# A change to a kernel

A Trainium2 kernel in Tile for eight cores. Each change is traced through the code before it is run; then its result is given, and at the end why.

## The inputs

From the reference program:

~~~python
kernel_name = 'mk_sandwich_d1_jaxref_r4_ddfb4d'
~~~

The reference program's inputs, by name, type and shape, before any split over the cores:

~~~text
L0_attn_hidden_states: bfloat16 [16, 512, 256]
L0_attn_ln_gamma: bfloat16 [256]
L0_attn_ln_beta: bfloat16 [256]
L0_attn_W_qkv: bfloat16 [768, 256]
L0_attn_b_qkv: bfloat16 [768]
L0_attn_W_out: bfloat16 [256, 256]
L0_attn_b_out: bfloat16 [256]
L0_ffn_router_kernel_DE: bfloat16 [256, 8]
L0_ffn_kernel_gating_EDF: bfloat16 [8, 256, 512]
L0_ffn_kernel_up_EDF: bfloat16 [8, 256, 512]
L0_ffn_kernel_down_EFD: bfloat16 [8, 512, 256]
~~~

## The kernel

This version passes the check below.

~~~python
from contextlib import ExitStack
import concourse.bass as bass
from concourse import mybir
from concourse.masks import make_identity, make_upper_triangular
F = mybir.ActivationFunctionType
A = mybir.AluOpType
BF = mybir.dt.bfloat16
F32 = mybir.dt.float32
I32 = mybir.dt.int32
X = mybir.AxisListType.X
ET = mybir.EngineType
PSUM = bass.MemoryType.PSUM
CAP = 128
SLOTS = 8 * CAP
EPS = 1e-5
WARM = 10
QKV = 12
SAFE = 310.0
def input_shard_spec():
    return {"L0_attn_hidden_states": (("core_a", "core_b", "hbm"), None, None)}
def rsqrt(nc, pool, v, n, name):
    y = pool.tile([128, n], F32, name=name + "_y")
    t = pool.tile([128, n], F32, name=name + "_t")
    nc.vector.tensor_scalar(y[:].bitcast(I32), v.bitcast(I32), -0.5, float(0x5F3759DF), A.mult, A.add)
    for _ in range(2):
        nc.vector.tensor_tensor(t[:], y[:], y[:], A.mult)
        nc.vector.scalar_tensor_tensor(t[:], t[:], -0.5, v, A.mult, A.mult)
        nc.vector.scalar_tensor_tensor(y[:], t[:], 1.5, y[:], A.add, A.mult)
    return y
U = "step of a chain on one engine"
L = "the next step is a long one"
def wait(n, brief=(), least=1):
    for k in range(1, n + 1):
        yield
        if k >= least and brief and brief[0]:
            return
def weave(streams):
    left = [[iter(s), n, 0] for s, n in streams]
    while left:
        one = min(left, key=lambda z: (z[2] + 1) / z[1])
        try:
            next(one[0])
            one[2] += 1
        except StopIteration:
            left.remove(one)
def kernel(tc, ins, outs):
    nc = tc.nc
    x_in = ins["L0_attn_hidden_states"]
    out = outs[0]
    with ExitStack() as es:
        cst = es.enter_context(tc.tile_pool(name="cst", bufs=1))
        wk = es.enter_context(tc.tile_pool(name="wk", bufs=2))
        pp = es.enter_context(tc.tile_pool(name="pp", bufs=1, space=PSUM))
        def ps(tag, bufs, shape, dt=F32):
            return pp.tile(shape, dt, tag=tag, bufs=bufs, name=tag)
        def rot(shape, dt=F32):
            n = 1
            for k in shape[1:]:
                n *= k
            w = 1024 if dt == F32 else 2048
            whole = ps("s", 3, [128, w], dt)
            t = whole[:, 0:n]
            if len(shape) == 3:
                t = t.rearrange("p (a b) -> p a b", a=shape[1])
            elif len(shape) == 4:
                t = t.rearrange("p (a b c) -> p a b c", a=shape[1], b=shape[2])
            return t
        sbig = rot
        ctp = lambda shape, dt=F32: ps("ct", 1, shape, dt)
        yp = lambda shape, dt=F32: ps("y", 1, shape, dt)
        start = ExitStack()
        start.enter_context(tc.manual_schedule(engines={ET.PE, ET.Activation, ET.DVE}))
        x = cst.tile([128, 8, 256], BF, name="x")
        xf = x_in.rearrange("b s h -> (b s) h").rearrange("(i p j) h -> p i j h", p=128, j=2)
        wq = cst.tile([128, 6, 256], BF, name="wq")
        wqv = ins["L0_attn_W_qkv"].rearrange("(t p) h -> p t h", p=128)
        nc.sync.dma_start(out=x[:, 0:4, :].rearrange("p (i j) h -> p i j h", j=2), in_=xf[:, 0:2])
        nc.scalar.dma_start(out=wq[:], in_=wqv)
        nc.sync.dma_start(out=x[:, 4:8, :].rearrange("p (i j) h -> p i j h", j=2), in_=xf[:, 2:4])
        idb = cst.tile([128, 128], BF, name="idb")
        make_identity(nc, idb[:])
        io = cst.tile([128, 1], I32, name="io")
        nc.gpsimd.iota(io[:], pattern=[[0, 1]], base=0, channel_multiplier=1)
        idf = cst.tile([128, 128], F32, name="idf")
        make_identity(nc, idf[:])
        ones = cst.tile([1, 128], BF, name="ones")
        nc.gpsimd.memset(ones[:], 1.0)
        gb = cst.tile([128, 2, 2], BF, name="gb")
        bqp = cst.tile([128, 8], BF, name="bqp")
        bv = cst.tile([128, 2], BF, name="bv")
        rt = cst.tile([128, 2, 8], BF, name="rt")
        bo = cst.tile([1, 256], BF, name="bo")
        nc.vector.memset(bqp[:], 0.0)
        bqv = ins["L0_attn_b_qkv"]
        with nc.allow_non_contiguous_dma(reason="small vectors"):
            nc.scalar.dma_start(out=gb[:, 0, :], in_=ins["L0_attn_ln_gamma"].rearrange("(c p) -> p c", p=128))
            nc.scalar.dma_start(out=gb[:, 1, :], in_=ins["L0_attn_ln_beta"].rearrange("(c p) -> p c", p=128))
            for g in range(4):
                nc.sync.dma_start(
                    out=bqp[32 * g : 32 * g + 16, :],
                    in_=bqv[0:512].rearrange("(t g d) -> g d t", g=4, d=16)[g],
                )
            nc.gpsimd.dma_start(out=bv[:], in_=bqv[512:768].rearrange("(c p) -> p c", p=128))
            nc.gpsimd.dma_start(out=rt[:], in_=ins["L0_ffn_router_kernel_DE"].rearrange("(c p) e -> p c e", p=128))
        nc.gpsimd.dma_start(out=bo[:], in_=ins["L0_attn_b_out"][None, :])
        wo = cst.tile([128, 2, 256], BF, name="wo")
        nc.sync.dma_start(out=wo[:], in_=ins["L0_attn_W_out"].rearrange("(t p) h -> p t h", p=128))
        wg = cst.tile([128, 8, 2, 512], BF, name="wg")
        wu = cst.tile([128, 8, 2, 512], BF, name="wu")
        wd = cst.tile([128, 8, 4, 256], BF, name="wd")
        for e in range(8):
            nc.sync.dma_start(out=wg[:, e], in_=ins["L0_ffn_kernel_gating_EDF"][e].rearrange("(c p) f -> p c f", p=128))
            nc.sync.dma_start(out=wu[:, e], in_=ins["L0_ffn_kernel_up_EDF"][e].rearrange("(c p) f -> p c f", p=128))
            nc.sync.dma_start(out=wd[:, e], in_=ins["L0_ffn_kernel_down_EFD"][e].rearrange("(c p) f -> p c f", p=128))
        io2 = cst.tile([128, 1], I32, name="io2")
        nc.vector.tensor_single_scalar(io2[:], io[:], 31, A.bitwise_and)
        bko = cst.tile([128, 1], F32, name="bko")
        nc.vector.tensor_scalar(bko[:], io2[:], 16.0, None, A.is_equal)
        grp = cst.tile([128, 1], I32, name="grp")
        nc.vector.tensor_single_scalar(grp[:], io[:], 5, A.arith_shift_right)
        low = cst.tile([128, 1], F32, name="low")
        nc.vector.tensor_scalar(low[:], io2[:], 16.0, None, A.is_lt)
        sel = cst.tile([128, 32], BF, name="sel")
        nc.vector.memset(sel[:], 0.0)
        for g in range(4):
            nc.vector.tensor_scalar(sel[:, g : g + 1], grp[:], float(g), low[:, 0:1], A.is_equal, A.mult)
        half = cst.tile([128, 1], F32, name="half")
        nc.gpsimd.memset(half[:], -0.5)
        zero = cst.tile([128, 256], BF, name="zero")
        nc.gpsimd.memset(zero[:], 0.0)
        upper = cst.tile([128, 128], BF, name="upper")
        make_upper_triangular(nc, upper[:], 1.0, diag=False)
        onesq = cst.tile([128, 128], BF, name="onesq")
        nc.gpsimd.memset(onesq[:], 1.0)
        iot8 = cst.tile([128, 8], F32, name="iot8")
        nc.gpsimd.iota(iot8[:], pattern=[[1, 8]], base=0, channel_multiplier=0, allow_small_or_imprecise_dtypes=True)
        iotm = cst.tile([128, 128], BF, name="iotm")
        nc.gpsimd.iota(iotm[:], pattern=[[1, 128]], base=-256, channel_multiplier=0, allow_small_or_imprecise_dtypes=True)
        ebase = cst.tile([128, 2, 8], BF, name="ebase")
        for q in range(2):
            nc.gpsimd.tensor_scalar_mul(ebase[:, q, :], iot8[:], CAP / 128)
        inb = cst.tile([128, 4], F32, name="inb")
        for g in range(4):
            nc.vector.tensor_scalar(inb[:, g : g + 1], grp[:], float(g), None, A.is_equal)
        gbf = cst.tile([128, 2, 2], F32, name="gbf")
        nc.gpsimd.tensor_copy(gbf[:], gb[:])
        bqf = cst.tile([128, 8], F32, name="bqf")
        nc.gpsimd.tensor_copy(bqf[:], bqp[:])
        rtf = cst.tile([128, 2, 8], F32, name="rtf")
        nc.gpsimd.tensor_copy(rtf[:], rt[:])
        nc.gpsimd.tensor_scalar(bqf[:, 4:8], bqf[:, 4:8], bko[:, 0:1], None, A.add)
        wT = cst.tile([128, 2, 8, 4, 32], BF, name="wT")
        nc.vector.memset(wT[:, :, :, :, 16:32], 0.0)
        wvT = cst.tile([128, 2, 256], BF, name="wvT")
        woT = cst.tile([128, 2, 256], BF, name="woT")
        QM = [cst.tile([128, 4, 4, 512], BF, name=f"QM{b}") for b in range(2)]
        KT = cst.tile([128, 4, 1024], BF, name="KT")
        va = cst.tile([128, 8, 16, 32], BF, name="va")
        nc.gpsimd.memset(va[:, :, :, 17:32], 0.0)
        nc.gpsimd.memset(va[:, :, :, 16:17], 1.0)
        for c in range(2):
            p = sbig([128, 6, 128], BF)
            for o in range(6):
                nc.tensor.transpose(p[:, o, :], wq[:, o, 128 * c : 128 * c + 128], idb[:])
            nc.scalar.activation(
                wT[:, c, :, :, 0:16],
                p[:, 0:4, :].rearrange("p o (t g s) -> p (o t) g s", g=4, s=16),
                F.Copy,
            )
            nc.scalar.activation(wvT[:, c, :].rearrange("p (o s) -> p o s", o=2), p[:, 4:6, :], F.Copy)
        warm = ctp([128, 512])
        for _ in range(WARM):
            nc.tensor.matmul(warm[:], wT[:, 0, 0].rearrange("p g s -> p (g s)"), wT[:, 0, 0:4].rearrange("p t g s -> p (t g s)"), start=True, stop=True)
        st = cst.tile([128, 8, 6], F32, name="st")
        mv = cst.tile([128, 8, 2], F32, name="mv")
        xn = cst.tile([128, 8, 256], BF, name="xn")
        xa = cst.tile([128, 8, 256], F32, name="xa")
        xnT = cst.tile([128, 2, 1024], BF, name="xnT")
        btot = cst.tile([128, 256], F32, name="btot")
        flags = cst.tile([1, 8], I32, name="flags")
        qk2 = cst.tile([1, 2], F32, name="qk2")
        xs = [nc.dram_tensor(f"xs{i}", [SLOTS, 256], BF).ap() for i in range(4)]
        yd = [nc.dram_tensor(f"yd{i}", [SLOTS, 256], BF).ap() for i in range(3)]
        for i in range(4):
            nc.sync.dma_start(
                out=xs[i].rearrange("(s p) d -> p s d", p=128), in_=zero[:].unsqueeze(1).to_broadcast([128, SLOTS // 128, 256])
            )
        nrs = cst.tile([128, 8], F32, name="nrs")
        def ln1(b):
            t0 = 4 * b
            for t in range(t0, t0 + 4):
                nc.vector.bn_stats(st[:, t, :], x[:, t, :])
            for t in range(t0, t0 + 4):
                nc.vector.bn_aggr(mv[:, t, :], st[:, t, :])
            ve = cst.tile([128, 4], F32, name=f"ve{b}")
            nc.vector.tensor_scalar(ve[:], mv[:, t0 : t0 + 4, 1], 1.0 + EPS, EPS * EPS, A.mult, A.add)
            r12 = rsqrt(nc, cst, ve[:], 4, f"r12{b}")
            for i in range(4):
                t = t0 + i
                nc.vector.tensor_scalar(xn[:, t, :], x[:, t, :], mv[:, t, 0:1], r12[:, i : i + 1], A.subtract, A.mult)
        def xa_of(b):
            v1 = cst.tile([128, 4], F32, name=f"v1{b}")
            nc.vector.tensor_scalar_add(v1[:], mv[:, 4 * b : 4 * b + 4, 1], EPS)
            r1 = rsqrt(nc, cst, v1[:], 4, f"r1{b}")
            for i in range(4):
                t = 4 * b + i
                nc.gpsimd.tensor_scalar(xa[:, t, :], x[:, t, :], mv[:, t, 0:1], r1[:, i : i + 1], A.subtract, A.mult)
                nc.gpsimd.tensor_tensor(xa[:, t, :], xa[:, t, :], btot[:], A.add)
        def qkv(b):
            sl = slice(512 * b, 512 * b + 512)
            for c in range(2):
                p = rot([128, 512], BF)
                for t in range(4):
                    nc.tensor.transpose(p[:, 128 * t : 128 * t + 128], xn[:, 4 * b + t, 128 * c : 128 * c + 128], idb[:])
                nc.scalar.activation(
                    xnT[:, c, sl], p[:], F.Identity, bias=gbf[:, 1, c : c + 1], scale=gbf[:, 0, c : c + 1]
                )
            yield
            mm = wk.tile([128, 2], F32, name="mm")
            late = []
            now_ = 512 if b else 256
            qs = wk.tile([128, 2, SLOTS], BF, name="xT", bufs=2)[:].rearrange("p c (t q) -> p (c t) q", t=2)
            for k in range(2):
                nqk = yp([128, 512])
                for t in range(4):
                    p = rot([128, 512])
                    for c in range(2):
                        nc.tensor.matmul(
                            p[:], wT[:, c, 4 * k + t].rearrange("p g s -> p (g s)"), xnT[:, c, sl], start=(c == 0), stop=(c == 1)
                        )
                    if len(late) == 2:
                        late.pop(0)()
                    sq = wk.tile([128, 512], BF, name=("sq", "qt")[t % 2])
                    bias = bqf[:, 4 * k + t : 4 * k + t + 1]
                    if k == 0:
                        nc.scalar.activation(qs[:, t, :], p[:], F.Identity, bias=bias)
                        for g in range(4):
                            nc.vector.tensor_scalar_mul(QM[b][:, t, g, 0:now_], qs[:, t, 0:now_], inb[:, g : g + 1])
                        (nc.vector, nc.gpsimd)[b == 0].tensor_tensor(sq[:], qs[:, t, :], qs[:, t, :], A.mult)
                    else:
                        nc.vector.tensor_scalar_add(KT[:, t, sl], p[:], bias)
                        nc.scalar.activation(sq[:], p[:], F.Square, bias=bias)
                    def norm(t=t, k=k, sq=sq, nqk=nqk):
                        nc.tensor.matmul(nqk[32 * t : 32 * t + 32, :], sel[:], sq[:], start=True, stop=True, tile_position=(0, 32 * t))
                        if t == 3:
                            nc.vector.tensor_reduce(mm[:, k : k + 1], nqk[:], X, A.max)
                    late.append(norm)
                    yield
            for kp in range(2):
                p = rot([128, 2, 256])
                for j in range(2):
                    kt = 2 * kp + j
                    for c in range(2):
                        nc.tensor.matmul(
                            p[:, j, :], xnT[:, c, 512 * b + 128 * kt : 512 * b + 128 * kt + 128], wvT[:, c, :],
                            start=(c == 0), stop=(c == 1), skip_group_check=True,
                        )
                if late:
                    late.pop(0)()
                nc.scalar.activation(
                    va[:, 4 * b + 2 * kp : 4 * b + 2 * kp + 2, :, 0:16], p[:].rearrange("p j (h d) -> p j h d", d=16), F.Copy
                )
                yield
            nc.vector.tensor_tensor(mm[:, 0:1], mm[:, 0:1], mm[:, 1:2], A.mult)
            pm = rot([128, 128])
            nc.tensor.transpose(pm[0:1, :], mm[:, 0:1], idf[:])
            nc.vector.tensor_reduce(qk2[:, b : b + 1], pm[0:1, :], X, A.max)
            nc.vector.tensor_scalar(flags[:, b : b + 1], qk2[:, b : b + 1], qk2[:, 0:1], SAFE * SAFE, A.max, A.is_gt)
            yield
            if b == 0:
                for t in range(4):
                    for g in range(4):
                        nc.vector.tensor_scalar_mul(QM[b][:, t, g, 256:512], qs[:, t, 256:512], inb[:, g : g + 1])
        def guard(flag, parts):
            unsafe = nc.values_load(
                flags[0:1, flag : flag + 1], engines=[ET.PE, ET.DVE, ET.Activation, ET.Pool, ET.SP], min_val=0, max_val=1
            )
            with tc.If(unsafe > 0):
                nm = wk.tile([128, 4, 128], BF, name="nm", bufs=1)
                nc.vector.memset(nm[:], 0.0)
                for b, qa, qb in parts:
                    with tc.For_i(0, 4) as t, tc.For_i(qa, qb, 128) as q0:
                        kt = KT[:, bass.ds(t, 1), 512 * b : 512 * b + 512].rearrange("p a k -> p (a k)")
                        for h in range(2):
                            for g in range(2):
                                p = (ctp, yp)[g]([128, 512])
                                qm = QM[b][:, bass.ds(t, 1), 2 * h + g, bass.ds(q0, 128)].rearrange("p a q -> p (a q)")
                                nc.tensor.matmul(p[:], qm, kt, start=True, stop=True)
                                col = 32 * (2 * h + g) + 16
                                nc.vector.tensor_reduce(nm[:, 2 * h + g, col : col + 1], p[:], X, A.max, negate=True)
                        pt = ctp([128, 4, 128], BF)
                        for g in range(4):
                            nc.tensor.transpose(pt[:, g, :], nm[:, g, :], idb[:])
                        qm = QM[b][:, bass.ds(t, 1), :, bass.ds(q0, 128)].rearrange("p a g q -> p (a g) q")
                        nc.vector.tensor_tensor(qm, qm, pt[:], A.add)
        x1 = xa
        res = xn
        st8 = {}
        blocks = [(0, 0), (0, 256), (1, 0), (1, 256)]
        def ptile():
            return wk.tile([128, 1024], BF, name="pt", bufs=6)
        def tiles(i):
            b, q0 = blocks[i]
            return slice(4 * b + q0 // 128, 4 * b + q0 // 128 + 2)
        def attn(i):
            (b, q0), nq = blocks[i], 256
            kk = 256 // nq
            hh = 512 // nq
            cts = wk.tile([128, 4, 256], BF, name="cts", bufs=1)[:, :, 0:nq]
            pend = []
            ct = None
            def av(t):
                for kc in range(4):
                    for g in range(4):
                        nc.tensor.matmul(
                            ct[32 * g : 32 * g + 32, t % 2, :],
                            va[:, 4 * b + kc, 4 * t + g, :],
                            pend[kc // kk][:, kc % kk, g, :],
                            start=(kc == 0 and t % 2 == 0),
                            stop=(kc == 3),
                            skip_group_check=True,
                            tile_position=(0, 32 * g),
                        )
                del pend[: 4 // kk]
                if t % 2 == 1:
                    nc.vector.tensor_copy(cts[:, t - 1 : t + 1, :], ct[:])
            for t in range(4):
                for kp in range(4 // kk):
                    s = sbig([128, kk, 4, nq])
                    for kc in range(kk):
                        k0 = 512 * b + 128 * (kp * kk + kc)
                        for h in range(4 // hh):
                            r = slice(hh * h, hh * h + hh)
                            nc.tensor.matmul(
                                s[:, kc, r, :], KT[:, t, k0 : k0 + 128], QM[b][:, t, r, q0 : q0 + nq], start=True, stop=True
                            )
                    pt = ptile()[:].rearrange("p (k g q) -> p k g q", k=kk, g=4)
                    nc.scalar.activation(pt, s, F.Exp, scale=0.25)
                    pend.append(pt)
                    if kp == (1 if kk == 1 else 0) and t > 0:
                        if t % 2 == 1:
                            ct = ctp([128, 2, nq])
                        av(t - 1)
                    yield
            av(3)
            st8[i] = cts
        def rsqrt_g(v, n, name):
            y = wk.tile([128, n], F32, name=name + "_y")
            t = wk.tile([128, n], F32, name=name + "_t")
            nc.vector.tensor_scalar(y[:].bitcast(I32), v.bitcast(I32), -0.5, float(0x5F3759DF), A.mult, A.add)
            yield U
            for _ in range(2):
                nc.vector.tensor_tensor(t[:], y[:], y[:], A.mult)
                yield U
                nc.vector.scalar_tensor_tensor(t[:], t[:], -0.5, v, A.mult, A.mult)
                yield U
                nc.vector.scalar_tensor_tensor(y[:], t[:], 1.5, y[:], A.add, A.mult)
                yield U
            return y
        def stats(src, nm, nt, power=False):
            m = wk.tile([128, 2, 2], F32, name=nm + "m")
            s6 = wk.tile([128, 2, 6], F32, name=nm + "s")
            for q in range(nt):
                nc.vector.bn_stats(s6[:, q, :], src[:, q, :])
            yield U
            for q in range(nt):
                nc.vector.bn_aggr(m[:, q, :], s6[:, q, :])
            v = wk.tile([128, nt], F32, name=nm + f"v{nt}")
            yield U
            nc.vector.tensor_scalar_add(v[:], m[:, 0:nt, 1], EPS)
            yield U
            if power:
                r = wk.tile([128, nt], F32, name=nm + "r")
                nc.gpsimd.tensor_tensor(r[:], v[:], half[:].to_broadcast([128, nt]), A.pow)
                yield U
            else:
                r = yield from rsqrt_g(v[:], nt, nm + f"r{nt}")
            return m, r
        def post(i):
            nq, nt, tl = 256, 2, tiles(i)
            cts = st8.pop(i)
            ctx = wk.tile([128, 2, 16, 16], BF, name="ctx", bufs=1)[:, 0:nt]
            p = rot([128, nt, 16, 32], BF)
            for q in range(nt):
                for t in range(4):
                    nc.tensor.transpose(
                        p[:, q, 4 * t : 4 * t + 4, :].rearrange("p h d -> p (h d)"), cts[:, t, 128 * q : 128 * q + 128], idb[:]
                    )
            rc = wk.tile([128, 2, 16], F32, name="rc", bufs=1)[:, 0:nt]
            nc.vector.reciprocal(rc, p[:, :, :, 16])
            yield U
            nc.vector.tensor_tensor(ctx, p[:, :, :, 0:16], rc.unsqueeze(3).to_broadcast([128, nt, 16, 16]), A.mult)
            yield from wait(2, past)
            p = rot([128, 2, nt, 128], BF)
            for c in range(2):
                for q in range(nt):
                    nc.tensor.transpose(p[:, c, q, :], ctx[:, q, 8 * c : 8 * c + 8, :].rearrange("p h d -> p (h d)"), idb[:])
            cT = wk.tile([128, 2, 2, 128], BF, name="cT", bufs=1)[:, :, 0:nt]
            nc.vector.tensor_copy(cT, p)
            yield from wait(2, past)
            po = rot([128, nt, 256])
            for q in range(nt):
                for c in range(2):
                    nc.tensor.matmul(po[:, q, :], cT[:, c, q, :], woT[:, c, :], start=(c == 0), stop=(c == 1), skip_group_check=True)
            tt_ = wk.tile([128, 2, 256], F32, name="tt_", bufs=1)[:, 0:nt]
            x1b = x1[:, tl, :]
            nc.vector.tensor_tensor(tt_, po, x1b, A.add)
            yield
            m, r = yield from stats(tt_, "la", nt)
            for q in range(nt):
                nc.vector.tensor_scalar(tt_[:, q, :], tt_[:, q, :], m[:, q, 0:1], r[:, q : q + 1], A.subtract, A.mult)
            yield L
            nc.vector.tensor_tensor(x1b, tt_, x[:, tl, :], A.add)
            yield L
            m, r = yield from stats(x1b, "lb", nt)
            xb = gr[i]["xb"][:]
            for q in range(nt):
                nc.gpsimd.tensor_scalar(xb[:, q, :], x1b[:, q, :], m[:, q, 0:1], r[:, q : q + 1], A.subtract, A.mult)
            yield from wait(5, past)
            p = rot([128, 2, nq])
            for q in range(nt):
                for c in range(2):
                    nc.tensor.transpose(p[:, c, 128 * q : 128 * q + 128], x1b[:, q, 128 * c : 128 * c + 128], idf[:])
            xTf = wk.tile([128, 2, 256], F32, name="xTf", bufs=1)[:, :, 0:nq]
            nc.vector.tensor_copy(xTf, p)
            yield from wait(2, past, 2)
            pl = rot([128, nt, 8])
            for q in range(nt):
                for c in range(2):
                    nc.tensor.matmul(
                        pl[:, q, :], xTf[:, c, 128 * q : 128 * q + 128], rtf[:, c, :], start=(c == 0), stop=(c == 1), skip_group_check=True
                    )
            lg = wk.tile([128, 2, 8], F32, name="lg")[:, 0:nt]
            m8 = wk.tile([128, 2, 8], F32, name="m8")[:, 0:nt]
            mi = wk.tile([128, 2, 8], mybir.dt.uint32, name="mi")[:, 0:nt]
            for q in range(nt):
                nc.vector.scalar_tensor_tensor(lg[:, q, :], nrs[:], m[:, q, 0:1], pl[:, q, :], A.mult, A.add)
            yield U
            for q in range(nt):
                nc.vector.max(m8[:, q, :], lg[:, q, :])
            yield U
            for q in range(nt):
                nc.vector.max_index(mi[:, q, :], m8[:, q, :], lg[:, q, :])
            yield U
            o12 = gr[i]["o12"][:]
            for k in range(2):
                nc.vector.tensor_tensor(
                    o12[:, k], iot8[:].unsqueeze(1).to_broadcast([128, nt, 8]), mi[:, :, k : k + 1].to_broadcast([128, nt, 8]), A.is_equal
                )
            yield U
            yield from route(i, o12)
            ng = wk.tile([128, 2, 9], F32, name="ng", bufs=1)[:, 0:nt]
            nc.vector.tensor_tensor(ng[:, :, 0:8], lg, m8[:, :, 0:1].to_broadcast([128, nt, 8]), A.subtract)
            nc.vector.tensor_tensor(ng[:, :, 8:9], m8[:, :, 1:2], m8[:, :, 0:1], A.subtract)
            ex = wk.tile([128, 2, 9], F32, name="ex", bufs=1)[:, 0:nt]
            sm = wk.tile([128, 2], F32, name="sm")[:, 0:nt]
            for q in range(nt):
                nc.scalar.activation(ex[:, q, :], ng[:, q, :], F.Exp, scale=r[:, q : q + 1])
            yield
            nc.vector.tensor_reduce(sm, ex[:, :, 0:8], X, A.add)
            yield U
            rs = wk.tile([128, 2], F32, name="rs")[:, 0:nt]
            nc.vector.reciprocal(rs, sm)
            yield U
            dd = wk.tile([128, 2], F32, name="dd")[:, 0:nt]
            nc.vector.scalar_tensor_tensor(dd, ex[:, :, 8], 1.0, rs, A.subtract, A.mult)
            yield from wait(2, past)
            ed = wk.tile([128, 2], F32, name="ed")[:, 0:nt]
            nc.scalar.activation(ed, dd, F.Exp)
            yield
            w12 = gr[i]["w"][:]
            w1 = w12[:, 0]
            nc.vector.tensor_scalar(ed, ed, 1.0, 2.0, A.add, A.mult)
            yield U
            nc.vector.reciprocal(w1, ed)
            yield U
            nc.vector.tensor_scalar(w12[:, 1], w1, -1.0, 0.5, A.mult, A.add)
            yield U
            if i > 1:
                yield from spread(i, o12, w12)
        def spread(i, o12, w12):
            ow = wk.tile([128, 2, 2, 8], F32, name="ow", bufs=1)
            nc.vector.tensor_tensor(ow[:], o12, w12.unsqueeze(3).to_broadcast([128, 2, 2, 8]), A.mult)
            yield U
            wb = wk.tile([128, 2, 8], BF, name="wb", bufs=1)
            nc.vector.tensor_tensor(wb[:], ow[:, 0], ow[:, 1], A.add)
            yield from wait(2, past)
            gw = gr[i]["gw"]
            p = rot([128, 2, 8, 128], BF)
            for q in range(2):
                for e in range(8):
                    nc.tensor.transpose(p[:, q, e, :], gw[:, q, e, :], idb[:])
            back = wk.tile([128, 2, 8, 128], BF, name="back", bufs=2)
            for q in range(2):
                nc.scalar.copy(back[:, q], p[:, q])
            pw = rot([128, 8])
            for e in range(8):
                for q in range(2):
                    nc.tensor.matmul(
                        pw[:, e : e + 1], gw[:, q, e, :], wb[:, q, e : e + 1], start=(q == 0), stop=(q == 1), skip_group_check=True
                    )
            gr[i]["ws"] = ws = wk.tile([128, 8], F32, name="ws")
            nc.vector.tensor_copy(ws[:], pw)
            gr[i]["back"] = back
            yield
        def route(i, o12):
            g = gr[i]
            sel8 = wk.tile([128, 2, 8], BF, name="sel8")
            nc.vector.tensor_tensor(sel8[:], o12[:, 0], o12[:, 1], A.add)
            yield U
            yield from wait(2, past)
            pc = rot([128, 3, 8])
            based = i < 3
            if based:
                nc.tensor.matmul(pc[:, 0:2, :], onesq[:], ebase[:], start=True, stop=False, skip_group_check=True)
            nc.tensor.matmul(pc[:, 0, :], upper[:], sel8[:, 0, :], start=not based, stop=True, skip_group_check=True)
            nc.tensor.matmul(pc[:, 1, :], onesq[:], sel8[:, 0, :], start=not based, stop=False, skip_group_check=True)
            nc.tensor.matmul(pc[:, 1, :], upper[:], sel8[:, 1, :], start=False, stop=True, skip_group_check=True)
            for q in range(2):
                nc.tensor.matmul(pc[0:1, 2, :], onesq[:, 0:1], sel8[:, q, :], start=(q == 0), stop=(q == 1), skip_group_check=True)
            if based:
                sl_ = wk.tile([128, 2, 2, 8], F32, name="sl_", bufs=1)
                nc.vector.tensor_tensor(sl_[:], o12, pc[:, 0:2, :].unsqueeze(1).to_broadcast([128, 2, 2, 8]), A.mult)
                yield U
            m1 = wk.tile([1, 1], F32, name="m1")
            nc.vector.tensor_reduce(m1[:], pc[0:1, 2, :], X, A.max)
            if based:
                with nc.allow_low_precision(reason="one nonzero whole number in each sum"):
                    nc.vector.tensor_reduce(g["idx"][:], sl_[:], X, A.add)
                yield U
            if i > 1:
                pos = wk.tile([128, 2, 8, 2], BF, name="pos", bufs=1)
                twice = lambda v: v.unsqueeze(3).to_broadcast([128, 2, 8, 2])
                counts = pc[:, 0:2, :]
                if based:
                    from0 = wk.tile([128, 2, 8], F32, name="from0", bufs=1)
                    nc.vector.scalar_tensor_tensor(
                        from0[:], iot8[:].unsqueeze(1).to_broadcast([128, 2, 8]), -float(CAP), counts, A.mult, A.add
                    )
                    yield U
                    counts = from0[:]
                nc.vector.scalar_tensor_tensor(pos[:], twice(sel8[:]), -256.0, twice(counts), A.mult, A.add)
                yield L
                g["gw"] = gw = wk.tile([128, 2, 8, 128], BF, name="gw", bufs=1)
                for q in range(2):
                    nc.vector.tensor_tensor(
                        gw[:, q].rearrange("p e (s k) -> p e s k", k=2),
                        iotm[:].rearrange("p (s k) -> p s k", k=2).unsqueeze(1).to_broadcast([128, 8, 64, 2]),
                        pos[:, q].unsqueeze(2).to_broadcast([128, 8, 64, 2]), A.is_equal,
                    )
                    yield U if q else L
            if not based:
                ready[i] = now[0]
            nc.vector.tensor_scalar(flags[:, 2 + i : 3 + i], m1[:], float(CAP), None, A.is_gt)
            if not based:
                return
            sc = []
            for q in range(2):
                for k in range(2):
                    one = nc.gpsimd.indirect_dma_start(
                        out=g["xs"],
                        out_offset=bass.IndirectOffsetOnAxis(ap=g["idx"][:, k, q : q + 1], axis=0),
                        in_=g["xb"][:, q, :],
                        in_offset=None,
                        bounds_check=SLOTS - 1,
                        oob_is_err=False,
                    )
                    for o in sc:
                        tc.declare_no_dep(one.ins, o, reason="scatters of one block write different rows")
                    sc.append(one.ins)
            g["xl"] = xl = wk.tile([128, 8, 256], BF, name="xl", bufs=2)
            nc.sync.dma_start(out=xl[:], in_=g["xs"].rearrange("(s p) d -> p s d", p=128))
            ready[i] = now[0]
        gr = []
        for i in range(4):
            gr.append(
                dict(
                    o12=cst.tile([128, 2, 2, 8], F32, name=f"o12{i}"),
                    idx=cst.tile([128, 2, 2], I32, name=f"idx{i}"),
                    w=cst.tile([128, 2, 2], F32, name=f"w{i}"),
                    xb=cst.tile([128, 2, 256], BF, name=f"xb{i}"),
                    xs=xs[i],
                    yd=yd[i] if i < 3 else None,
                )
            )
        def dense(ids, into):
            xT, wf, y = {}, {}, {}
            for i in ids:
                g = gr[i]
                xT[i] = ptile()[:, 0:512].rearrange("p (c q) -> p c q", c=2)
                p = ctp([128, 2, 256], BF)[:]
                for c in range(2):
                    for q in range(2):
                        nc.tensor.transpose(p[:, c, 128 * q : 128 * q + 128], g["xb"][:, q, 128 * c : 128 * c + 128], idb[:])
                nc.vector.tensor_copy(xT[i], p)
                wf[i] = wk.tile([128, 2, 2, 8], F32, name=f"wf{i % 2}", bufs=1)
                nc.vector.tensor_tensor(wf[i][:], g["o12"][:], g["w"][:].unsqueeze(3).to_broadcast([128, 2, 2, 8]), A.mult)
                nc.vector.tensor_tensor(wf[i][:, 0], wf[i][:, 0], wf[i][:, 1], A.add)
                y[i] = ptile()[:].bitcast(F32).rearrange("p (q d) -> p q d", q=2)
                nc.vector.memset(y[i], 0.0)
            hh = ptile()[:].rearrange("p (f q) -> p f q", f=4)
            th = ptile()[:, 0:256]
            with tc.For_i(0, 8) as e:
                for i in ids:
                    for f in range(4):
                        p = ctp([128, 2, 256])[:]
                        for k, w in enumerate((wg, wu)):
                            for c in range(2):
                                nc.tensor.matmul(
                                    p[:, k, :],
                                    w[:, bass.ds(e, 1), c, 128 * f : 128 * f + 128].rearrange("p a f -> p (a f)"),
                                    xT[i][:, c, :], start=(c == 0), stop=(c == 1),
                                )
                        nc.scalar.activation(th, p[:, 0, :], F.Tanh, scale=0.5)
                        nc.vector.scalar_tensor_tensor(th, th, 1.0, p[:, 0, :], A.add, A.mult)
                        nc.vector.tensor_tensor(hh[:, f, :], th, p[:, 1, :], A.mult)
                    for q in range(2):
                        p = ctp([128, 256])[:]
                        for f in range(4):
                            nc.tensor.matmul(
                                p, hh[:, f, 128 * q : 128 * q + 128],
                                wd[:, bass.ds(e, 1), f, :].rearrange("p a d -> p (a d)"), start=(f == 0), stop=(f == 3),
                            )
                        nc.vector.scalar_tensor_tensor(
                            y[i][:, q, :], p, wf[i][:, 0, q, bass.ds(e, 1)], y[i][:, q, :], A.mult, A.add
                        )
            for i in ids:
                if into is not None:
                    nc.vector.tensor_copy(into, y[i])
                else:
                    run(out_ln(i, y[i], y[i], nc.vector))
        late = []
        count = [0]
        held = [False]
        def due(n, f):
            late.append((count[0] + n, f))
        def flush(all_=False):
            while late and (all_ or late[0][0] <= count[0]):
                late.pop(0)[1]()
        def experts(gate_in, up_in, down):
            for e in range(8):
                pgu = rot([128, 2, 4, 128])
                for k, (w, src) in enumerate(((wg, gate_in(e)), (wu, up_in(e)))):
                    for f in range(4):
                        for c in range(2):
                            nc.tensor.matmul(
                                pgu[:, k, f, :], w[:, e, c, 128 * f : 128 * f + 128], src[:, c, :],
                                start=(c == 0), stop=(c == 1), skip_group_check=True,
                            )
                th = wk.tile([128, 4, 128], BF, name="th")
                nc.scalar.activation(th[:], pgu[:, 0], F.Tanh, scale=0.5)
                hh = wk.tile([128, 4, 128], BF, name="hh", bufs=4)
                up, cp = pgu[:, 1], None
                if past[0]:
                    ub = wk.tile([128, 4, 128], BF, name="ub")
                    cp = nc.scalar.copy(ub[:], up)
                    up = ub[:]
                a_ = wk.tile([128, 4, 128], BF, name="a_")
                one = nc.vector.scalar_tensor_tensor(a_[:], th[:], 1.0, pgu[:, 0], A.add, A.mult)
                if cp is not None:
                    tc.declare_no_dep(one.ins, cp.ins, reason="both only read the tile")
                tick(2, False)
                nc.vector.tensor_tensor(hh[:], a_[:], up, A.mult)
                flush()
                due(2, lambda e=e, hh=hh: down(e, hh))
                count[0] += 1
                unit()
                tick()
                yield
        def prep(i):
            gr[i]["xT"] = xT = wk.tile([128, 2, SLOTS], BF, name="xT", bufs=2)
            if i == 3:
                for c in range(2):
                    p = rot([128, SLOTS])
                    for h in range(2):
                        for q in range(2):
                            nc.tensor.matmul(
                                p[:, 512 * h : 512 * h + 512],
                                gr[i]["xb"][:, q, 128 * c : 128 * c + 128],
                                gr[i]["gw"][:, q, 4 * h : 4 * h + 4, :].rearrange("p e s -> p (e s)"),
                                start=(q == 0), stop=(q == 1),
                            )
                    (nc.vector.tensor_copy, nc.scalar.copy)[c](xT[:, c, :], p)
                return
            xl = gr[i]["xl"]
            p = rot([128, 2, SLOTS], BF)
            for c in range(2):
                for j in range(8):
                    nc.tensor.transpose(p[:, c, 128 * j : 128 * j + 128], xl[:, j, 128 * c : 128 * c + 128], idb[:])
            for c in range(2):
                (nc.vector.tensor_copy, nc.scalar.copy)[c](xT[:, c, :], p[:, c, :])
        def ffn_sorted(i):
            g = gr[i]
            xT = g["xT"]
            keep = {}
            def down_back(e, hh):
                y = rot([128, 256]) if e == 7 else ctp([128, 256])
                for f in range(4):
                    nc.tensor.matmul(y[:], hh[:, f, :], wd[:, e, f, :], start=(f == 0), stop=(f == 3))
                held[0] = True
                while "back" not in g:
                    unit()
                    tick(4)
                ys = wk.tile([128, 512], BF, name=("sq", "qt")[e % 2])[:, 0:256]
                held[0] = False
                nc.scalar.activation(ys, y[:], F.Identity, scale=g["ws"][:, e : e + 1])
                due(1, lambda: back(e, ys))
            def back(e, ys):
                if e == 0:
                    keep["y"] = yp([128, 2, 256])
                for q in range(2):
                    nc.tensor.matmul(
                        keep["y"][:, q, :], g["back"][:, q, e, :], ys, start=(e == 0 and q == 0), stop=(e == 7), skip_group_check=True
                    )
                if e == 7:
                    y = keep["y"]
                    if i == 2:
                        y = wk.tile([128, 2, 256], F32, name="tt_", bufs=1)
                        nc.scalar.copy(y[:], keep["y"][:])
                    st8[("y", i)] = y
                    gone[i] = now[0]
            def down(e, hh):
                if e % 2 == 0:
                    held[0] = past[0] and e % 4 == 2
                    keep["y"] = (ctp if held[0] else yp)([128, 2, 256])
                y = keep["y"]
                for f in range(4):
                    nc.tensor.matmul(y[:, e % 2, :], hh[:, f, :], wd[:, e, f, :], start=(f == 0), stop=(f == 3), skip_group_check=True)
                if e % 2 == 1:
                    held[0] = False
                    ys = wk.tile([128, 512], BF, name=("sq", "qt")[e // 2 % 2])[:].rearrange("p (j d) -> p j d", j=2)
                    nc.scalar.copy(ys, y[:])
                    nc.scalar.dma_start(out=g["yd"][128 * e - 128 : 128 * e + 128, :].rearrange("(j p) d -> p j d", j=2), in_=ys)
                if e == 7:
                    gather()
            def gather():
                yg = wk.tile([128, 2, 2, 256], BF, name="yg", bufs=1)
                for q in range(2):
                    for k in range(2):
                        nc.gpsimd.indirect_dma_start(
                            out=yg[:, q, k, :],
                            out_offset=None,
                            in_=g["yd"],
                            in_offset=bass.IndirectOffsetOnAxis(ap=g["idx"][:, k, q : q + 1], axis=0),
                            bounds_check=SLOTS - 1,
                            oob_is_err=False,
                        )
                st8[("y", i)] = yg
                gone[i] = now[0]
            xe = lambda e: xT[:, :, CAP * e : CAP * e + CAP]
            yield from experts(xe, xe, down_back if i > 1 else down)
        def combine(i):
            g, yg = gr[i], st8.pop(("y", i))
            y = wk.tile([128, 2, 256], F32, name="yv", bufs=1)
            for q in range(2):
                nc.gpsimd.tensor_scalar_mul(y[:, q, :], yg[:, q, 0, :], g["w"][:, 0, q : q + 1])
            yield
            for q in range(2):
                yield L
                nc.vector.scalar_tensor_tensor(y[:, q, :], yg[:, q, 1, :], g["w"][:, 1, q : q + 1], y[:, q, :], A.mult, A.add)
            yield L
            yield from out_ln(i, y, y, nc.gpsimd)
        def overflow(ids, col, into=None):
            full = nc.values_load(flags[0:1, col : col + 1], engines=[ET.PE, ET.DVE, ET.Activation, ET.Pool, ET.SP], min_val=0, max_val=1)
            with tc.If(full > 0):
                dense(ids, into)
        def out_ln(i, y, t_, eng):
            tl = tiles(i)
            m, r = yield from stats(y, "lc", 2, True)
            for q in range(2):
                eng.tensor_scalar(t_[:, q, :], y[:, q, :], m[:, q, 0:1], r[:, q : q + 1], A.subtract, A.mult)
            for q in range(2):
                eng.tensor_tensor(res[:, tl.start + q, :], t_[:, q, :], x1[:, tl.start + q, :], A.add)
        def run(g):
            for _ in g:
                pass
        ln1(0)
        first = qkv(0)
        next(first)
        ln1(1)
        for _ in range(QKV - 1):
            next(first)
        guard(0, [(0, 0, 256)])
        run(first)
        start.close()
        def misc():
            for c in range(2):
                p = rot([128, 2, 128], BF)
                for o in range(2):
                    nc.tensor.transpose(p[:, o, :], wo[:, o, 128 * c : 128 * c + 128], idb[:])
                nc.vector.tensor_copy(woT[:, c, :].rearrange("p (o s) -> p o s", o=2), p[:])
            pr = rot([128, 8])
            for c in range(2):
                nc.tensor.matmul(pr[:], onesq[:], rt[:, c, :], start=(c == 0), stop=(c == 1))
            nc.vector.tensor_scalar_mul(nrs[:], pr[:], -1.0)
            yield
            pb = rot([128, 256])
            for c in range(2):
                nc.tensor.matmul(pb[0:1, :], bv[:, c : c + 1], woT[:, c, :], start=(c == 0), stop=False)
            nc.tensor.matmul(pb[0:1, :], ones[0:1, 0:1], bo[:], start=False, stop=True)
            bt = cst.tile([1, 256], F32, name="bt")
            nc.vector.tensor_copy(bt[:], pb[0:1, :])
            bhi = cst.tile([1, 256], BF, name="bhi")
            nc.vector.tensor_copy(bhi[:], bt[:])
            blo = cst.tile([1, 256], BF, name="blo")
            nc.vector.tensor_tensor(blo[:], bt[:], bhi[:], A.subtract)
            pb2 = rot([128, 256])
            nc.tensor.matmul(pb2[:], ones[:], bhi[:], start=True, stop=False)
            nc.tensor.matmul(pb2[:], ones[:], blo[:], start=False, stop=True)
            nc.vector.tensor_copy(btot[:], pb2[:])
            xa_of(0)
            yield
            xa_of(1)
            yield from qkv(1)
        ev = [
            QM[i // 2][:].rearrange("p t g q -> p (t g q)")[:, 4096 * (i % 2) : 4096 * (i % 2) + 4096].rearrange("p (r n) -> p r n", r=8)
            for i in range(4)
        ]
        ov = out.rearrange("b s h -> (b s) h").rearrange("(r i p j) h -> i p r (j h)", p=128, i=4, j=2)
        incs = {}
        END = object()
        def step(g):
            while True:
                v = next(g, END)
                if v is END:
                    return False
                if v is not U and v is not L:
                    return True
        beside = []
        now = [0.0]
        def advance(z):
            v = next(z[0], END)
            if v is END:
                beside.remove(z)
            else:
                z[1], z[2] = v is not U and v is not L, v is L
        def unit():
            now[0] += 1.6
            if past[0]:
                for z in [z for z in beside if z[1]]:
                    z[1] = False
                    advance(z)
        def tick(n=2, long=True):
            if past[0]:
                for _ in range(n):
                    for z in [z for z in beside if not z[1] and (long or not z[2])]:
                        advance(z)
        def posts(i):
            yield from post(i)
        def part(i, j):
            if j is None:
                return i, ev[i], ov[i]
            w = slice(256 * j, 256 * j + 256)
            return i + j, ev[i][:, :, w], ov[i][:, :, w]
        def send(i, j=None):
            cc = col[0]
            k, to, _ = part(i, j)
            tl = tiles(i)
            mine = res[:, tl, :].rearrange("p t h -> p (t h)") if j is None else res[:, tl.start + j, :]
            incs[k] = cc.remote_dma_broadcast_einops(to, mine, remote_sem=cc.sems[k], repeat="R p f -> S p R f")
        def recv(i, j=None):
            cc = col[0]
            k, to, rows = part(i, j)
            cc.wait_inc(cc.sems[k], incs[k], acquire=[to])
            nc.sync.dma_start(out=rows, in_=to)
        def until(c):
            while not c():
                if past[0]:
                    unit()
                    tick(4)
                yield
        def close(i):
            while gone[i] is None or now[0] < gone[i] + (9, 7, 0)[i]:
                yield
            if i < 2:
                yield from combine(i)
            else:
                y = st8.pop(("y", i))
                yield U
                yield from out_ln(i, y, y, nc.gpsimd)
            yield from wait(1 if i else 3)
            while held[0]:
                yield
            overflow([i], 2 + i)
            send(i)
            yield from wait(2 if i else 4)
            recv(i)
        def prepare(i):
            if i < 4 and ready[i] is not None and now[0] >= ready[i] + (10 if i < 3 else 2) and "xT" not in gr[i]:
                prep(i)
        def filler():
            for i in range(4):
                yield from until(lambda: ready[i] is not None and (past[0] or now[0] >= ready[i] + 10))
                if "xT" not in gr[i]:
                    prep(i)
                    yield
                if i == 1:
                    yield from until(lambda: past[0])
                if i > 0:
                    beside.append([close(i - 1), True, False])
                for n, _ in enumerate(ffn_sorted(i)):
                    if n > 2:
                        prepare(i + 1)
                    yield
            flush(True)
            while beside:
                unit()
                tick(4)
            y = st8[("y", 3)]
            overflow([3], 5, y[:])
            run(out_ln(3, y, wk.tile([128, 2, 256], F32, name="tt_", bufs=1), nc.vector))
            for j in range(2):
                send(3, j)
            for j in range(2):
                recv(3, j)
        past, col = [False], []
        ready, gone = [None] * 4, [None] * 4
        with tc.manual_schedule(engines={ET.PE, ET.Activation, ET.Pool, ET.SP}):
            side, fill = [misc()], filler()
            for i in range(4):
                for n, _ in enumerate(attn(i)):
                    side = [g for g in side if step(g)]
                    now[0] += 1.2
                    if i >= 2 and n % 2:
                        step(fill)
                if i == 0:
                    while side:
                        side = [g for g in side if step(g)]
                    guard(1, [(0, 256, 512), (1, 0, 512)])
                side.append(posts(i))
            beside += [[g, False, False] for g in side]
            past[0] = True
            col.append(es.enter_context(tc.collective(replica_groups=[list(range(8))], shared_outs=[QM[0][:], QM[1][:]], sems=5)))
            with tc.manual_schedule(engines={ET.DVE}):
                while step(fill):
                    pass
~~~

## The check

Each version is built for the chip and then run in the instruction-level simulator with its race detector on. The run must end, and the outputs must be finite and agree with the reference within bounds. A version can fail by a data race, a semaphore race, a deadlock, NaN or inf, wrong values, a read of memory that it has not written, or a refusal by the build. The simulator fills memory that was never written with NaN and refuses most reads of bytes that still belong to an earlier tile. Tile gives a tile its slot at its first write; tiles of one tag take their slots in the order in which the code first writes them, while other ready work may be reordered; a deadlock over slots is found when the kernel is built. The race detector takes semaphore waits and drains, with what follows from them, as order. Queue order serves between TensorE's matmuls and transposes, except in the row-tile case below; on another engine it does not order a compute instruction's write after an earlier compute instruction's read, whatever the distance. It also counts as data races, when nothing orders them, two engines on one PSUM bank and 32-partition quadrant, reads included; two matmuls from different row tiles of one tiling mode into one bank and quadrant; and two Pool instructions in which different Q7 cores both read or both write the same 16 partitions, the cores being counted from each operand's start partition. A wait on an engine's compute instruction covers its earlier compute instructions. Most reads of SBUF or PSUM bytes last written under another tensor's name are refused, padding included.

## Change 1, to the kernel above

~~~diff
--- before.py
+++ after.py
@@ -637,8 +637,38 @@
         def flush(all_=False):
             while late and (all_ or late[0][0] <= count[0]):
                 late.pop(0)[1]()
-        def experts(gate_in, up_in, down):
+        def hurried(e, gate_in, up_in, down):
+            p = [rot([128, 4, 128]) for _ in range(2)]
+            for k, (w, src) in enumerate(((wg, gate_in(e)), (wu, up_in(e)))):
+                for f in range(4):
+                    for c in range(2):
+                        nc.tensor.matmul(
+                            p[k][:, f, :], w[:, e, c, 128 * f : 128 * f + 128], src[:, c, :],
+                            start=(c == 0), stop=(c == 1), skip_group_check=True,
+                        )
+            tile_ = lambda name, **k: [wk.tile([128, 4, 128], BF, name=name, **k)[:, 2 * h : 2 * h + 2, :] for h in range(2)]
+            th, ub, a_, hh = tile_("th"), tile_("ub"), tile_("a_"), tile_("hh", bufs=4)
+            f2 = [slice(0, 2), slice(2, 4)]
+            tanh = [nc.scalar.activation(th[h], p[0][:, f2[h], :], F.Tanh, scale=0.5) for h in range(2)]
+            for h in range(2):
+                nc.scalar.copy(ub[h], p[1][:, f2[h], :])
+            for h in range(2):
+                one = nc.vector.scalar_tensor_tensor(a_[h], th[h], 1.0, p[0][:, f2[h], :], A.add, A.mult)
+                if h == 0:
+                    tc.declare_no_dep(one.ins, tanh[1].ins, reason="both only read the tile")
+            for h in range(2):
+                nc.vector.tensor_tensor(hh[h], a_[h], ub[h], A.mult)
+            flush()
+            due(2, lambda: down(e, hh))
+        def experts(gate_in, up_in, down, last=8):
             for e in range(8):
+                if e == last:
+                    hurried(e, gate_in, up_in, down)
+                    count[0] += 1
+                    unit()
+                    tick()
+                    yield
+                    return
                 pgu = rot([128, 2, 4, 128])
                 for k, (w, src) in enumerate(((wg, gate_in(e)), (wu, up_in(e)))):
                     for f in range(4):
@@ -694,9 +724,10 @@
             xT = g["xT"]
             keep = {}
             def down_back(e, hh):
-                y = rot([128, 256]) if e == 7 else ctp([128, 256])
+                y = rot([128, 256]) if e > (5 if i == 3 else 6) else ctp([128, 256])
                 for f in range(4):
-                    nc.tensor.matmul(y[:], hh[:, f, :], wd[:, e, f, :], start=(f == 0), stop=(f == 3))
+                    h = hh[f // 2][:, f % 2, :] if type(hh) is list else hh[:, f, :]
+                    nc.tensor.matmul(y[:], h, wd[:, e, f, :], start=(f == 0), stop=(f == 3))
                 held[0] = True
                 while "back" not in g:
                     unit()
@@ -748,7 +779,7 @@
                 st8[("y", i)] = yg
                 gone[i] = now[0]
             xe = lambda e: xT[:, :, CAP * e : CAP * e + CAP]
-            yield from experts(xe, xe, down_back if i > 1 else down)
+            yield from experts(xe, xe, down_back if i > 1 else down, 7 if i == 3 else 8)
         def combine(i):
             g, yg = gr[i], st8.pop(("y", i))
             y = wk.tile([128, 2, 256], F32, name="yv", bufs=1)
@@ -908,8 +939,16 @@
                 tick(4)
             y = st8[("y", 3)]
             overflow([3], 5, y[:])
-            run(out_ln(3, y, wk.tile([128, 2, 256], F32, name="tt_", bufs=1), nc.vector))
+            t_ = wk.tile([128, 2, 256], F32, name="tt_", bufs=1)
+            t1 = wk.tile([128, 2, 256], F32, name="yv", bufs=1)
+            m, r = yield from stats(y, "lc", 2, True)
+            nb = wk.tile([128, 1], F32, name="nb")
+            nc.vector.scalar_tensor_tensor(nb[:], m[:, 1, 0:1], -1.0, r[:, 1:2], A.mult, A.mult)
+            norm0 = nc.vector.tensor_scalar(t_[:, 0, :], y[:, 0, :], m[:, 0, 0:1], r[:, 0:1], A.subtract, A.mult)
+            norm1 = nc.scalar.activation(t1[:, 1, :], y[:, 1, :], F.Identity, scale=r[:, 1:2], bias=nb[:, 0:1])
+            tc.declare_no_dep(norm1.ins, norm0.ins, reason="both only read the tile")
             for j in range(2):
+                nc.vector.tensor_tensor(res[:, 6 + j, :], (t_, t1)[j][:, j, :], x1[:, 6 + j, :], A.add)
                 send(3, j)
             for j in range(2):
                 recv(3, j)
~~~

### Trace

1. The hunks, in order.
 - New `hurried`: two `rot([128, 4, 128])` PSUM tiles (tag "s", 3 slots of two banks), and two tiles each of `th`, `ub`, `a_` (2 slots) and `hh` (4 slots). It has two Tanh and two copies on ScalarE, four VectorE ops and one `declare_no_dep`.
 - `experts` gains `last`; at `e == last` it calls `hurried` and returns.
 - `down_back`: `y` comes from `rot` for e = 6 and 7 when i = 3; `hh` may be a list of two views.
 - `ffn_sorted` passes `last=7` for i = 3.
 - The tail of `filler`: `out_ln(3, ...)` is written out inline, with tiles `tt_`, `yv` and `nb`, one normalisation on VectorE and one on ScalarE, a `declare_no_dep`, and the adds into `res` placed before each `send`.

2. Slots of `hh`. Does `tile_("hh", bufs=4)` need a fifth slot? Block 3 writes one tile for each of e = 0..6, then two for e = 7. `due(2, ...)` makes `down(4)` run in the flush of e = 6. `down(5)` runs in the flush inside `hurried`, after both `hh` writes. So tiles 5, 6, 7a and 7b are live, which is four. 7a takes the slot of e = 3 and 7b that of e = 4, and both were read earlier in PE order. It closes.

3. Slots of `th`, `ub`, `a_`. Two each, and the pair of e = 7 replaces those of e = 5 and e = 6. The readers of those are the VectorE ops of those trips, already issued. `ub` is used in the passing loop only when `past[0]`, which holds for block 3 by then. No cycle forms.

4. PSUM slots of tag "s". Call the slot of `pgu` for e = 6 A; `p[0]` takes B and `p[1]` takes C. At 128×4 fp32, each of the two tiles fills 512 fp32, exactly the first bank of its slot. After that `flush(True)` issues `down(6)`, whose `rot` takes A, and `down(7)`, whose `rot` takes B. A waits for the VectorE and ScalarE readers of trip 6, B for those of `p[0]`. All are issued earlier, so there is no deadlock.

5. Order in `late`. Inside `hurried`, `flush()` comes before `due(2, ...)`, as in the loop. At the end the list gives down 6, back 5, down 7, back 6, back 7. The first `back` with `start` is e = 0 and `e == 7` is last, so `keep["y"]` is complete and `st8[("y", 3)]` is set. It closes.

6. Indices of `hh`. `hh[f // 2][:, f % 2, :]` gives f = 0, 1 from the first tile and f = 2, 3 from the second, and those views were written by `hh[h]` from `p[...][:, f2[h], :]`. Each is a [128, 128] stationary operand. The unwritten halves of the tiles are never read.

7. The ordering of reads of `p[0]`. The lines are `tanh = [nc.scalar.activation(th[h], p[0][:, f2[h], :], F.Tanh, scale=0.5) ...]` and `one = nc.vector.scalar_tensor_tensor(a_[h], th[h], 1.0, p[0][:, f2[h], :], A.add, A.mult)`, with `tc.declare_no_dep(one.ins, tanh[1].ins, ...)` for h = 0. Which banks do `one` (h = 0) and `tanh[1]` read? `one` reads fp32 columns 0..255 of `p[0]`, `tanh[1]` reads columns 256..511. Both lie in the same 2 KiB bank, on all 128 partitions.

8. In the passing loop the same declaration is between a read of `pgu[:, 0]` and a copy of `pgu[:, 1]`. There each half is 512 fp32, a full bank, so the two engines were in different banks. Here the split is inside one bank, so that argument is lost. The Trainium skill's PSUM page states that ScalarE and VectorE reading one bank and quadrant at once collide, even with disjoint columns and reads only.

9. Does another wait order the two? `one` (h = 0) needs `th[0]`, written by `tanh[0]`. `th[0]` and `th[1]` are separate tiles, so this wait reaches `tanh[0]` only. `a_[0]` replaces a tile read by VectorE alone. The matmul wait is on PE. The first VectorE op that needs a later ScalarE instruction is `one` for h = 1 (through `th[1]`), which comes after. In the other direction, `tanh[1]` writes a `th` slot whose earlier VectorE readers are of previous trips, so it does not wait for `one`. ScalarE issues `tanh[1]` right behind `tanh[0]`, while VectorE is released by `tanh[0]`. The two are unordered on one bank, and the check counts that.

10. Copies of `p[1]`. They read the bank of another slot, and no VectorE op reads `p[1]`. The second `one` follows `tanh[1]` through `th[1]`. Nothing more here.

11. The tail. For i = 3 `y` is `keep["y"]` itself, a `yp([128, 2, 256])` tile: 512 fp32, one bank. `norm0` on VectorE reads `y[:, 0, :]`, `norm1` on ScalarE reads `y[:, 1, :]`, and `declare_no_dep(norm1.ins, norm0.ins)` drops the edge. `norm1` waits for `nb`, which VectorE issues before `norm0`; `norm0` waits for `r` from Pool. Neither waits for the other, so this is a second pair of the same kind.

12. Values of the tail. `nb` is −mean·r for q = 1, so `norm1` gives y·r − mean·r, equal to `norm0`'s formula. `t1[:, 1, :]` and `t_[:, 0, :]` are the only halves read. The bias and scale are [128, 1] fp32 in SBUF, legal for ScalarE. `yield from stats(...)` inside `filler` yields only `U`, which `step` skips. `tt_` and `yv` were last used by `close(2)` and `combine(1)`; the `while beside` loop ends `close(2)` first, and `close(1)` has run well before. Each `res[:, 6 + j, :]` is written before `send(3, j)` reads it.

13. Weighing. Slots, values, indices and the deferred order hold. Two pairs of reads on ScalarE and VectorE share a bank with their ordering edge declared away, and no other wait supplies it. The first met is `tanh[1]` against the first `one` in `hurried`; `norm1` against `norm0` follows. They do not depend on data, since block 3 always takes this path. The forecast is a data race on a PSUM bank.

Verdict before the run: it fails with a data race (chance of passing: 7 in 100).

### Result

The version failed with a data race.

~~~text
concourse.bass_interp.WorkerRaceCondition: Worker process crashed during simulation: 3 (exit code 1), 5 (exit code 1), 8 (exit code 1)
Worker 3 raised bass_rust.PsumBankConflict: PSUM bank conflict (core 2): DVE READ(s_3435) and the earlier Activation READ(s_3435) both use PSUM bank 2, partitions 0-31, and nothing orders them: the earlier instruction is Activation instruction #201 and engine DVE is only synchronized with Activation instructions through #200. Two engines may not access one 2048-byte PSUM bank within the same 32-partition quadrant at the same time, reads included and whether or not their bytes overlap (here partitions 0-127 on Activation and 0-127 on DVE): the bank is one single-ported RAM per partition and the [cut]
Prior Instruction I-3462 : ACT Activation wait:S[DVE_88]>=549 out=[dt.bfloat16@th_3454_set+256:[[512, 128], [1, 256]]] in=[dt.float32@s_3435_set+256:[[1024, 128], [1, 256]], 0, 0.5, 0] func=ActivationFunctionType.Tanh  update:S[Activation_88]++1 layer=timed_kernel
Current Instruction I-3465 : DVE TensorScalarPtr wait:S[Activation_88]>=201 out=[dt.bfloat16@a__3457_set:[[512, 128], [1, 256]]] in=[dt.bfloat16@th_3453_set:[[512, 128], [1, 256]], 1, dt.float32@s_3435_set:[[1024, 128], [1, 256]]] op0=AluOpType.add reverse0=False op1=AluOpType.mult reverse1=False apply_transpose=False is_tensor_scalar_addr=False is_scalar_tensor_tensor=True is_tensor_tensor_scan=False negate_second_output=False  update:S[DVE_88]++1 layer=timed_kernel
Prior Instruction Traceback:
File "kernel.py", line 974, in kernel
while step(fill):
File "kernel.py", line 855,
~~~

## Trying a fix

Steps 7 to 9 found this fault: Activation #201, I-3462, is `tanh[1]` reading s_3435 from column 256, and DVE I-3465 is the h = 0 `one`, ordered only through #200, on bank 2. Step 11 gives the same slip at `norm0` and `norm1`, mended too.

~~~diff
--- before.py
+++ after.py
@@ -639,20 +639,19 @@
                 late.pop(0)[1]()
         def hurried(e, gate_in, up_in, down):
-            p = [rot([128, 4, 128]) for _ in range(2)]
+            p = [rot([128, 2, 4, 128]) for _ in range(2)]
             for k, (w, src) in enumerate(((wg, gate_in(e)), (wu, up_in(e)))):
                 for f in range(4):
                     for c in range(2):
                         nc.tensor.matmul(
-                            p[k][:, f, :], w[:, e, c, 128 * f : 128 * f + 128], src[:, c, :],
+                            p[k][:, f // 2, f % 2, :], w[:, e, c, 128 * f : 128 * f + 128], src[:, c, :],
                             start=(c == 0), stop=(c == 1), skip_group_check=True,
                         )
             tile_ = lambda name, **k: [wk.tile([128, 4, 128], BF, name=name, **k)[:, 2 * h : 2 * h + 2, :] for h in range(2)]
             th, ub, a_, hh = tile_("th"), tile_("ub"), tile_("a_"), tile_("hh", bufs=4)
-            f2 = [slice(0, 2), slice(2, 4)]
-            tanh = [nc.scalar.activation(th[h], p[0][:, f2[h], :], F.Tanh, scale=0.5) for h in range(2)]
+            tanh = [nc.scalar.activation(th[h], p[0][:, h, 0:2, :], F.Tanh, scale=0.5) for h in range(2)]
             for h in range(2):
-                nc.scalar.copy(ub[h], p[1][:, f2[h], :])
+                nc.scalar.copy(ub[h], p[1][:, h, 0:2, :])
             for h in range(2):
-                one = nc.vector.scalar_tensor_tensor(a_[h], th[h], 1.0, p[0][:, f2[h], :], A.add, A.mult)
+                one = nc.vector.scalar_tensor_tensor(a_[h], th[h], 1.0, p[0][:, h, 0:2, :], A.add, A.mult)
                 if h == 0:
                     tc.declare_no_dep(one.ins, tanh[1].ins, reason="both only read the tile")
@@ -945,7 +944,6 @@
             nb = wk.tile([128, 1], F32, name="nb")
             nc.vector.scalar_tensor_tensor(nb[:], m[:, 1, 0:1], -1.0, r[:, 1:2], A.mult, A.mult)
-            norm0 = nc.vector.tensor_scalar(t_[:, 0, :], y[:, 0, :], m[:, 0, 0:1], r[:, 0:1], A.subtract, A.mult)
-            norm1 = nc.scalar.activation(t1[:, 1, :], y[:, 1, :], F.Identity, scale=r[:, 1:2], bias=nb[:, 0:1])
-            tc.declare_no_dep(norm1.ins, norm0.ins, reason="both only read the tile")
+            nc.vector.tensor_scalar(t_[:, 0, :], y[:, 0, :], m[:, 0, 0:1], r[:, 0:1], A.subtract, A.mult)
+            nc.scalar.activation(t1[:, 1, :], y[:, 1, :], F.Identity, scale=r[:, 1:2], bias=nb[:, 0:1])
             for j in range(2):
                 nc.vector.tensor_tensor(res[:, 6 + j, :], (t_, t1)[j][:, j, :], x1[:, 6 + j, :], A.add)
~~~

Each half of `p[0]` now has its own bank of the two-bank slot, so the declared pair reads different banks, as in the passing loop. Slot count and size stay the same, and only written columns are read. In the tail the edge between `norm0` and `norm1` returns, so ScalarE follows VectorE on the single bank of `y`. The remaining risk is a fault in the tail that the first stop hid. Chance of passing: 87 in 100.

The patched version passed the check.

The pass bears out the first pair's cause. The fault is cured: the gate halves sit in two banks, and their overlap stays. In the tail ScalarE still does one normalisation but now waits for `norm0`'s read, so that overlap is given up, as one bank demands. No run reported the tail pair or tested either hunk alone, and the patched version was not run on a chip. `p[1]`, also spread over two banks, needed no mending.

## Why change 1 failed

The rule comes from the message and from the Trainium skill's PSUM page alike: ScalarE and VectorE may not access one 2 KiB bank in one 32-partition quadrant at once, reads included.

Before the change one Tanh read all of `pgu[:, 0]`, and the VectorE op waited for it through `th`. The declared pair lay in two banks.

A chip would be harmed when the reads overlap: that page measured an error and mostly wrong data, at disjoint columns too.

The trace in hindsight. The forecast before the first run was right, and for the cause reported. Steps 7 to 9 decided it. Recounted, these hold as well: four live `hh` tiles, slots A, B and C of tag "s", and the order down 6, back 5, down 7, back 6, back 7.

Step 11's second pair was not reported, since the simulation stopped earlier. It rests on the code: `keep["y"]` fills one bank, and neither read waits for the other. The patched version puts that edge back.

Its pass supports steps 2 to 6 for the lines it keeps, and step 12 too, since `norm1`'s formula still runs on ScalarE there and its values agree with the reference within bounds.

To carry over. Before declaring away the edge between a ScalarE and a VectorE access of PSUM, two reads included, check that the two share no 2 KiB bank within one 32-partition quadrant, or that another wait orders them. Splitting a read of one bank into column halves gives neither.
